# A change to a kernel

A Trainium2 kernel in raw Bass. Each change is traced through the code before it is run; then its result is given, and at the end why.

## The inputs

From the reference program:

~~~python
kernel_name = 'mk_conv_seq_d4_conv_nchw16_r4_045031'
~~~

The reference program's inputs, by name, type and shape:

~~~text
x: float32 [16, 16, 32, 32]
L0_conv_pn_g: float32 [1024]
L0_conv_pn_b: float32 [1024]
L0_conv_Wqk_p: float32 [1024, 2048]
L0_conv_Wv_p: float32 [1024, 1024]
L0_conv_conv_p_w: float32 [128, 1, 3, 3]
L0_conv_conv_p_b: float32 [128]
L0_conv_Wout_p: float32 [1024, 1024]
L0_conv_pln_g: float32 [1024]
L0_conv_pln_b: float32 [1024]
L0_conv_Wqk_w: float32 [1024, 2048]
L0_conv_wn_g: float32 [16384]
L0_conv_wn_b: float32 [16384]
L0_conv_Wv_w: float32 [16384, 1024]
L0_conv_conv_w_w: float32 [128, 1, 3, 3]
L0_conv_conv_w_b: float32 [128]
L0_conv_Wout_w: float32 [1024, 16384]
L1_conv_w1: float32 [16, 16, 3, 3]
L1_conv_b1: float32 [16]
L1_conv_w2: float32 [16, 16, 3, 3]
L1_conv_b2: float32 [16]
L2_conv_w1: float32 [16, 16, 3, 3]
L2_conv_b1: float32 [16]
L2_conv_w2: float32 [16, 16, 3, 3]
L2_conv_b2: float32 [16]
L3_conv_alpha_param: float32 []
L3_conv_beta_param: float32 []
~~~

## The kernel

This version passes the check below. Parts that the changes do not touch are left out, as marked.

~~~python
from contextlib import ExitStack
import concourse.bass as bass
from concourse import mybir
F32 = mybir.dt.float32
ALU = mybir.AluOpType
ACT = mybir.ActivationFunctionType
AX = mybir.AxisListType
P = 128
B, C, S = 16, 16, 32
HEADS = 8
PS = 8
PPW = S // PS
TOK = B * PPW * PPW
PD = PS * PS * C
WD = S * S * C
DH = PD // HEADS
KC = PD // P
TT = TOK // P
NBLK = TT * HEADS
BL = B // TT
G = 4
RG = S // G
WP = S + 2
ROWF = WP * B
ROW = S * B
NSLOT = 4
SLOTF = KC * 1024
HALFF = SLOTF // 2
PREFIX = ["q", "V0", "V1", "V2", "V3", "V4", "k", "V5", "V6", "V7", "v", "wq", "V8", "V9", "wk", "V10", "o",
          "V11", "V12", "V13", "V14", "V15"]
NV = WD // P // KC
NO = WD // 1024
STEPS = 10
NCH = 4
CC = C // NCH
EARLY = 24
SLOTS = STEPS * NCH
LOOP_FROM = NCH + 3
LOOPS = (SLOTS + 1 - LOOP_FROM) // NCH
LOOP_END = LOOP_FROM + NCH * LOOPS
LN_EPS, D_EPS, DT = 1e-5, 1e-6, 0.01
LN2 = 0.6931471805599453
NCONV = 4
WS = 2
EDGES = (0, 6, 12, 18, 24, 28, 32)
SLOTS_OF = tuple(e // WS for e in EDGES[1:])
WAVES = len(SLOTS_OF)
NPIECE = 4
QUAD = 32
# ... lines 50 to 58 left out
def halo_rows(eng, copy, shifts, w, layer, source, waits, halo_sem):
    a_, b_ = columns(w, layer)
    src, halo = source
# ... lines 62 to 65 left out
    for dw in shifts:
        copy(halo[dw * QUAD:(dw + 1) * QUAD, 1:G, at], cols(slice(P - QUAD, P), 0, G - 1, dw)).then_inc(halo_sem, 1)
    for n, dw in enumerate(shifts):
        eng.wait_ge(halo_sem, (w * NCONV + layer) * 2 * len(shifts) + n + 1)
        copy(halo[dw * QUAD:dw * QUAD + C, 0:G - 1, at], cols(slice(0, C), 1, G, dw)).then_inc(halo_sem, 1)
def parts(x):
    return [(2, S)] if x < NCH - 1 else [(2, S // 2 + 1), (S // 2 + 1, S)]
def early_columns(half):
    return (EARLY, S) if half else (0, EARLY)
def conv_done(w, layer):
# ... lines 76 to 82 stand in the diff
    _at += _w
NPARAM = _at
UX = ((1, "SV"), (-1, "-SV"))
UY = ((0, "2DV"), (1, "DV"), (-1, "DV"))
UXY = ((2, "DS"), (1, "2DS"), (-1, "-2DS"), (-2, "-DS"))
UYY = ((0, "6DD"), (1, "4DD"), (-1, "4DD"), (2, "DD"), (-2, "DD"))
UXX = ((0, "-2SS"), (2, "SS"), (-2, "SS"))
# ... lines 90 to 100 stand in the diff
        def sem(name):
            return ctx.enter_context(nc.semaphore(name))
        ring = sb("ring", NSLOT * SLOTF)
        prm = sb("prm", NPARAM)
        ones = sb("ones", P)
        xw = sb("xw", P * B + B)
        xa = sb("xa", G * ROWF)
        reg_a = sb("reg_a", 2048)
# ... lines 109 to 113 left out
        reg_g = sb("reg_g", 2048)
        small = sb("small", 896)
        bank = ctx.enter_context(nc.psum_tensor("bank", [P, 8, 512], F32))
        def par(name):
            a, b = COL[name]
            return prm[:, a:b]
        ident = par("ident")
        slot = [ring[:, r * SLOTF:(r + 1) * SLOTF].rearrange("p (k n) -> p k n", k=KC) for r in range(NSLOT)]
        half = [ring[:, r * HALFF:(r + 1) * HALFF].rearrange("p (k n) -> p k n", k=KC) for r in range(2 * NSLOT)]
# ... lines 123 to 134 left out
        xa4 = xa[:, :].rearrange("p (g w b) -> p g w b", g=G, b=B)
# ... lines 136 to 146 left out
        logit, lmax, wexp, wwt, omd, fct, line, ds, nds = (sm(2) for _ in range(9))
        eps_ln = sm(1)
        dst = sm(TOK // 4)
        dt_ab, five_ab, ten_ab = (sm(2) for _ in range(3))
        neg_b, mid = (sm(1) for _ in range(2))
# ... lines 152 to 176 stand in the diff
        def halo_waits(w, layer):
            if layer == 0:
# ... lines 179 to 182 left out
        def arena(cols):
            la[0] += cols
            return ring[:, la[0] - cols:la[0]]
        u = [reg_a[:, x * ROWF:(x + 1) * ROWF] for x in range(3)] + [reg_g[:, 0:ROWF]]
        u3 = lambda c: u[c].rearrange("p (w b) -> p w b", b=B)
# ... lines 188 to 210 stand in the diff
        k1 = len(PREFIX)
        thin_kinds = [kind for kind in PREFIX if kind[0] in "Vw"]
        U_W = 2 * (max(thin_kinds.index("wq"), thin_kinds.index("wk")) + 1)
        U_V = 2 * len(thin_kinds)
        U_ALL = U_V + 2 * NO
        def released(k, h):
            kind = PREFIX[k] if k < k1 else None
# ... lines 218 to 221 left out
            return pe["slot_used"], 2 * (thin_kinds.index(kind) if kind else len(thin_kinds) + k - k1) + h + 1
        @block.sync
# ... lines 224 to 242 stand in the diff
                        src = contiguous(wv_w[int(kind[1:])], h)
                    sp.dma_start(half[2 * (k % NSLOT) + h], src).then_inc(ld_half[2 * (k % NSLOT) + h], 16)
            for s_ in range(NO - 1):
                r = (k1 + s_) % NSLOT
                for h in range(2):
                    sp.wait_ge(*released(k1 + s_ - NSLOT, h))
                    sp.dma_start(half[2 * r + h], contiguous(wout_w[s_], h)).then_inc(ld_half[2 * r + h], 16)
            r = (k1 + NO - 1) % NSLOT
            for n in range(NPIECE):
                if n % 2 == 0:
                    sp.wait_ge(*released(k1 + NO - 1 - NSLOT, n // 2))
# ... lines 254 to 287 stand in the diff
                    at_ = slice(0 if a_ == 2 else (a_ - 1) * B, ROW if b_ == S else (b_ - 1) * B)
                    sp.dma_start(out[x * P:(x + 1) * P, at_], x3[:, x, at_]).then_inc(st_out, 16)
            sp.wait_ge(st_out, 16 * (NCH + 1))
        @block.tensor
        def _(te):
# ... lines 293 to 295 left out
            def project_t(k, first, between={}):
                for h in range(HEADS):
# ... lines 298 to 304 left out
                    for c in range(KC):
                        if first == 0 and h == 0:
                            te.wait_ge(ac["fl"], c + 1)
                        ins = te.matmul(bank[:, 4 + n % 2, (h % 2) * TOK:(h % 2 + 1) * TOK],
# ... lines 309 to 312 left out
            def thin(k, lhs, b_, n0, start, stop, pieces=False, inside=None):
                for c in range(KC):
# ... lines 315 to 320 left out
                    for j in range(4):
                        ins = te.matmul(bank[32 * j:32 * j + 32, b_, n0:n0 + 256], lhs(c),
# ... lines 323 to 409 left out
            for n in range(4):
# ... lines 411 to 415 left out
                for c in range(HEADS):
                    ins = te.matmul(bank[:, 4 + n % 2, :], pf_t[:, t * HEADS + c, :],
# ... lines 418 to 424 left out
            def conv(w, layer):
                a_, b_ = columns(w, layer)
                src, halo = halo_source(layer)
# ... lines 428 to 443 left out
                te.wait_ge(ve["halo"], 4 * (w * NCONV + layer + 1))
                te.matmul(out_(0, G - 1), hmats[0:6 * C, layer, :], halo[0:6 * C, 0:G - 1, a_ * B:b_ * B],
                          start=False, stop=True, skip_group_check=True)
                te.matmul(out_(G - 1, G), hmats[0:6 * C, layer + NCONV, :], halo[0:6 * C, G - 1, a_ * B:b_ * B],
                          start=False, stop=True, skip_group_check=True).then_inc(pe["conv"], 1)
            for s_ in range(NO):
# ... lines 450 to 512 stand in the diff
                              start=True, stop=True).then_inc(pe["edge"], 1)
        @block.vector
        def _(v):
            n_order = [0]
            def then(ins):
                n_order[0] += 1
                ins.then_inc(ve["order"], 1)
                v.wait_ge(ve["order"], n_order[0])
# ... lines 521 to 528 left out
            for w2 in range(2):
                ins = v.tensor_reduce(reg_g[:, w2 * 256:(w2 + 1) * 256],
# ... lines 531 to 650 left out
            v.wait_ge(po["zero"], 1)
            for t in range(TT):
                tr = reg_b[:, 1024 * (1 - t):1024 * (2 - t)].rearrange("p (w n) -> p w n", n=32)
                then(v.transpose(tr, rows[:, t, :].rearrange("p (r w c) -> p w r c", r=2, w=S)))
# ... lines 655 to 660 stand in the diff
                then(v.tensor_scalar(w0[:, h * P:(h + 1) * P], wv_s[:, h * P:(h + 1) * P], nds[:, h:h + 1], None, ALU.mult))
            then(v.transpose(t1, wv_s))
            then(v.transpose(t2, w0))
            r3 = lambda a: a.rearrange("p (k b) -> p k b", b=2 * B)
            cb = lambda n: par(n).unsqueeze(2).to_broadcast([P, KC, 2 * B])
            then(v.tensor_tensor(r3(t1), r3(t1), cb("cw_w"), ALU.mult))
# ... lines 667 to 672 stand in the diff
                xv = xa4[:, :, 1 + a_:1 + b_, :]
                v.scalar_tensor_tensor(
                    xv, bank[:, layer % 2, 0:G * (b_ - a_) * B].rearrange("p (g w b) -> p g w b", g=G, b=B),
                    par("conv_b")[:, layer:layer + 1], xv, ALU.add, ALU.add).then_inc(ve["conv"], 1)
# ... lines 677 to 682 left out
            v.tensor_tensor(mid, five_ab[:, 0:1], five_ab[:, 1:2], ALU.add).then_inc(ve["scales"], 1)
            def halo_and_conv(w, layer):
                halo_rows(v, v.tensor_copy, (1, 2), w, layer, halo_source(layer), halo_waits(w, layer), ve["halo"])
                if layer % 2:
                    conv(w, layer)
            for s_ in range(NO):
# ... lines 689 to 692 left out
                v.wait_ge(pe["slot_used"], U_V + 2 * (s_ + 1))
                tr = reg_b[:, 1024 + 256 * m:1024 + 256 * (m + 1)]
                v.transpose(tr, bank[:, 4 + m, 0:256]).then_inc(ve["bank_turn"], 1)
                v.wait_ge(ve["bank_turn"], s_ + NSLOT + 1)
                xv = xa4[:, :, 1 + WS * s_:1 + WS * (s_ + 1), :]
                got = tr.rearrange("p (g w b) -> p g w b", g=G, b=2 * B)[:, :, :, 0:B]
# ... lines 699 to 749 stand in the diff
                x3c = x3[:, x, :].rearrange("p (w b) -> p w b", b=B)
                for n, (a_, b_) in enumerate(parts(x)):
                    v.wait_ge(pe["edge"], x + n + 1)
                    got = bank[:, EDGE_BANK[x] + n, 0:(b_ - a_) * B].rearrange("p (w b) -> p w b", b=B)
                    inner = x3c[:, a_ - 1:b_ - 1, :]
                    v.scalar_tensor_tensor(inner, got, 0.7, inner, ALU.mult, ALU.add).then_inc(ve["fin"], 1)
                    w0, w1 = (0 if a_ == 2 else S - 1), (S if b_ == S else 1)
                    step, from_ = max(w1 - w0 - 1, 1), (b_ - a_ - 1 if a_ > 2 else 0)
# ... lines 758 to 769 left out
        def _(a):
# ... lines 771 to 826 left out
            for w, layer in CONV_ORDER:
# ... lines 828 to 832 left out
                a.wait_ge(pe["conv"], w * NCONV + layer + 1)
                a.activation(xb4[:, :, 1 + a_:1 + b_, :],
                             bank[:, layer % 2, 0:G * (b_ - a_) * B].rearrange("p (g w b) -> p g w b", g=G, b=B),
                             ACT.Relu, bias=par("conv_b")[:, layer:layer + 1]).then_inc(ac["conv"], 1)
            def slot_step(k, q, new, old):
# ... lines 838 to 874 stand in the diff
                slot_step(k, k % 2, True, k > 1)
            with a.Fori(1, LOOPS + 1) as i:
# ... lines 877 to 881 left out
        def _(p):
            p.memset(xa[:, :], 0.0).then_inc(po["zero"], 1)
            p.wait_ge(pe["scores"], 4)
            p.memset(reg_d[:, :], 0.0).then_inc(po["zero"], 1)
# ... lines 886 to 941 stand in the diff
    dv = np.eye(S, k=1) - np.eye(S, k=-1)
    edge = np.eye(S)
    edge[0], edge[S - 1] = edge[1], edge[S - 2]
    ops = {"SV": sv / 8, "DV": dv / 8, "SS": sv @ sv / 64, "DS": dv @ sv / 64, "DD": dv @ dv / 64}
# ... lines 946 to 952 stand in the diff
    import concourse.bacc as bacc
    from concourse.bass_utils import run_bass_kernel_spmd
# ... lines 955 to 957 left out
    x8 = x.reshape(TT, BL, C, PPW, PS, PPW, PS)
    d["x_patch"] = x8.transpose(4, 6, 2, 0, 5, 3, 1).reshape(P, KC * TOK)
# ... lines 960 to 966 stand in the diff
    d["wout_w"] = by_slot.transpose(6, 0, 2, 1, 4, 3, 7, 5, 8).reshape(NO, P, SLOTF)
# ... lines 968 to 975 stand in the diff
    cols = {
        "pn_g": L0["pn_g"].reshape(P, KC), "pn_b": L0["pn_b"].reshape(P, KC),
# ... lines 978 to 982 left out
        "conv_b": np.tile(conv_b.T, (RG, 1)),
        "alpha": np.broadcast_to(a["L3_conv_alpha_param"].reshape(1, 1), (P, 1)),
# ... lines 985 to 1002 stand in the diff
    y = r.results[0]["out"].reshape(C, S, S, B)
    return np.ascontiguousarray(y.transpose(3, 0, 1, 2))
~~~

## The check

Each version is built for the chip and then run in the instruction-level simulator with its race detector on. The run must end, and the outputs must be finite and agree with the reference within bounds. A version can fail by a data race, a semaphore race, a deadlock, NaN or inf, wrong values, a read of memory that it has not written, or a refusal by the build. The simulator fills memory that was never written with NaN and refuses most reads of bytes that still belong to an earlier tile.

## Change 1, to the kernel above

~~~diff
--- before.py
+++ after.py
@@ -76,7 +76,7 @@
     return w * NCONV // 2 + layer // 2 + 1
 PARAMS = [("pn_g", KC), ("pn_b", KC), ("pln_g", KC), ("pln_b", KC), ("wn_g", P), ("wn_b", P),
           ("cp_w", 9), ("cp_b", 1), ("cw_w", KC), ("cw_b", KC), ("conv_b", NCONV), ("alpha", 1), ("beta", 1),
-          ("ident", P), ("mask", P), ("pool", P)]
+          ("ident", P), ("mask", P), ("pool", P), ("even", 1), ("odd", 1)]
 COL, _at = {}, 0
 for _n, _w in PARAMS:
     COL[_n] = (_at, _at + _w)
@@ -90,11 +90,13 @@
 MATS = ["SV", "-SV", "DV", "2DV", "SS", "-2SS", "DS", "2DS", "-2DS", "-DS", "DD", "4DD", "6DD"]
 NF = (S - 2) * B
 EDGE_BANK = (3, 4, 0, 1)
-NVM = 2 * len(MATS) * S
+MIXED, OUTER, STEP = 2, 3, 7
+ONE, MINUS_TWO, ALPHA, BETA = range(2 * len(MATS), 2 * len(MATS) + 4)
+NVM = (BETA + 1) * S
 TURNS = NCH - 1
-U_PIECES = 1 + 2 * TURNS
+SEL = 2 * S - RG
 def build(nc, x_patch, x_window, x_conv, params, wqk_p, wv_p, wout_p, wqk_w, wv_w, wout_w,
-          conv_band, conv_halo, vmats, edge, image, out):
+          conv_band, conv_halo, vmats, edge, select, image, out):
     with ExitStack() as ctx:
         def sb(name, cols):
             return ctx.enter_context(nc.sbuf_tensor(name, [P, cols], F32))
@@ -152,25 +154,29 @@
         wft = sm(KC * 2 * B)
         ld_patch, ld_prm, ld_win, ld_img = sem("ld_patch"), sem("ld_prm"), sem("ld_win"), sem("ld_img")
         ld_half = [sem(f"ld_half{r}") for r in range(2 * NSLOT)]
-        ld_band, ld_vm, ld_edge = sem("ld_band"), sem("ld_vm"), sem("ld_edge")
+        ld_band, ld_vm, ld_edge, ld_sel = sem("ld_band"), sem("ld_vm"), sem("ld_edge"), sem("ld_sel")
         pe = {n: sem("pe_" + n) for n in (
             "slot_used", "patch_mean", "patch_var", "win_mean", "pool", "win_var", "pl_mean", "pl_var", "qkv",
-            "scores", "vt", "pt", "attn", "out", "ds", "conv", "fld1", "fld2", "fldxy", "edge")}
+            "scores", "vt", "pt", "attn", "out", "ds", "conv", "fld1", "fld2", "fldxy", "step", "hn", "edge", "chunk")}
         ve = {n: sem("ve_" + n) for n in (
             "order", "consts", "patch_centred", "fl", "pool_sums", "win_sums", "win_centred", "win_sq_sums", "xw", "pl_sums",
             "pl_sq_sums", "pln", "negmax", "prob", "pf", "dsl", "stage", "conv", "bank_turn", "img",
-            "clip1", "clipxy", "clip2", "slope", "outer", "cross", "kh", "diff", "clipd", "u", "scales", "fin", "halo")}
+            "clip1", "clipxy", "clip2", "slope", "outer", "khk", "khh", "clipd", "u", "scales", "mats", "fin", "halo", "u_in", "band")}
         ac = {n: sem("ac_" + n) for n in (
             "order", "patch_sq", "patch_std", "fl", "win_sq", "win_std", "pl_std", "qkv", "vt", "exp", "pt", "rows",
-            "wwk", "wv", "conv", "p2", "sqr", "sqxy", "lnw", "psq", "w15", "lnd", "inv", "end_k", "up_h", "ends", "x3", "halo")}
-        po = {n: sem("po_" + n) for n in ("zero", "bandz", "padz", "cxy", "m", "num", "absum", "hn", "pad")}
-        st_image = [sem(f"st_image{h}") for h in range(2)]
-        ld_u, ld_turn = [sem(f"ld_u{c}") for c in range(NCH)], [sem(f"ld_turn{c}") for c in range(NCH)]
+            "wwk", "wv", "conv", "p2", "sqr", "sqxy", "lnw", "psq", "w15", "lnk", "lnh", "invk", "invh", "low_h", "clip_h", "x3",
+            "halo", "u_in")}
+        po = {n: sem("po_" + n) for n in ("zero", "bandz", "padz", "cxy", "m", "num", "cross", "clip_k", "pad")}
+        st_image, ld_u = sem("st_image"), [sem(f"ld_u{c}") for c in range(NCH)]
+        ld_turn = [[sem(f"ld_turn{t}_{c}") for c in range(NCH)] for t in range(1, NCH)]
         ld_last, st_out = [sem(f"ld_last{n}") for n in range(NPIECE)], sem("st_out")
         block = ctx.enter_context(nc.Block())
         CB = (RG + 2) * C
         bands = reg_c[:, 0:3 * NCONV * CB].rearrange("p (m n) -> p m n", n=CB)
         hmats = xw[:, 0:2 * NCONV * P].rearrange("p (m n) -> p m n", n=P)
+        NB, NH = 3 * NCONV * 3 * C, NCONV * C
+        band_in, halo_in = reg_g[:, 0:NB], reg_g[0:6 * C, NB:NB + NH].rearrange("p (m n) -> p m n", n=C)
+        band_of = [reg_g[:, 640 + n * NB:640 + (n + 1) * NB] for n in range(2)]
         halo_of = {0: reg_e[:, :].rearrange("p (g n) -> p g n", g=G), 1: reg_f[:, :].rearrange("p (g n) -> p g n", g=G)}
         def halo_source(layer):
             return (xa4, halo_of[0]) if layer % 2 == 0 else (xb4, halo_of[1])
@@ -188,23 +194,20 @@
         x3 = arena(NCH * ROW).rearrange("p (x n) -> p x n", x=NCH)
         edge_m = arena(P)
         dual = lambda cols: [arena(cols) for _ in range(2)]
-        vm = arena(NVM)
+        vm, sel = arena(NVM), arena(C * SEL)
         turned = arena(TURNS * NCH * ROWF).rearrange("p (t c n) -> p t c n", t=TURNS, c=NCH)
         u_in = lambda c: u[c][:, B:(S + 1) * B]
-        fld = dual(5 * NF)
-        p2, cxy, mxy, slope = dual(NF), dual(NF), dual(NF), dual(NF)
-        ab, abs_ = dual(2 * NF), dual(NF)
-        num = dual(2 * NF)
-        lnw, den = dual(NF), dual(2 * NF)
-        kh = dual(2 * NF)
-        end_k, up_h, sqm = dual(NF), dual(NF), dual(NF)
+        u_half = lambda c, half: u[c][:, B + early_columns(half)[0] * B:B + early_columns(half)[1] * B]
+        f01, f34, mix = dual(2 * NF), dual(2 * NF), dual(NF)
+        p2, cxy, cross, mxy, sqm, num, slope, lnw = (dual(NF) for _ in range(8))
+        ab, den, inv_h, kh = dual(2 * NF), dual(2 * NF), dual(NF), dual(2 * NF)
+        clip_k, low_h, clip_h = dual(NF), dual(NF), dual(NF)
         assert la[0] <= NSLOT * SLOTF
         def bank_set(q):
             return 5 - 5 * q
-        def fields_in(q, n, m=1):
-            return bank[:, bank_set(q) + n:bank_set(q) + n + m, 0:NF]
-        def mat(name, first, quad):
-            n = MATS.index(name) + (0 if first else len(MATS))
+        def pair(q):
+            return bank[:, bank_set(q):bank_set(q) + 2, 0:NF]
+        def mat(n, quad):
             return vm[quad * QUAD:(quad + 1) * QUAD, n * S:(n + 1) * S]
         def half_ready(eng, k, h):
             eng.wait_ge(ld_half[2 * (k % NSLOT) + h], 16 * (k // NSLOT + 1))
@@ -224,19 +227,17 @@
         def _(sp):
             sp.dma_start(reg_a[:, :], x_patch).then_inc(ld_patch, 16)
             sp.dma_start(xw[:, 0:P * B], x_window).then_inc(ld_win, 16)
-            columns_of = lambda w, h: w[:, :, h * PD // 2:(h + 1) * PD // 2]
             contiguous = lambda w, h: w[:, h * HALFF:(h + 1) * HALFF].rearrange("p (k n) -> p k n", k=KC)
             for k, kind in enumerate(PREFIX):
                 for h in range(2):
                     if k >= NSLOT:
                         sp.wait_ge(*released(k - NSLOT, h))
                     if kind in ("q", "k"):
-                        n0 = 0 if kind == "q" else PD
-                        src = columns_of(wqk_p.rearrange("(p k) n -> p k n", k=KC)[:, :, n0:n0 + PD], h)
+                        src = contiguous(wqk_p[("q", "k").index(kind)], h)
                     elif kind == "v":
-                        src = columns_of(wv_p.rearrange("(p k) n -> p k n", k=KC), h)
+                        src = contiguous(wv_p, h)
                     elif kind == "o":
-                        src = columns_of(wout_p.rearrange("(h d) n -> d h n", d=DH), h)
+                        src = contiguous(wout_p, h)
                     elif kind in ("wq", "wk"):
                         src = contiguous(wqk_w[("wq", "wk").index(kind)], h)
                     else:
@@ -254,34 +255,30 @@
                 sp.dma_start(ring[:, r * SLOTF + n * SLOTF // NPIECE:r * SLOTF + (n + 1) * SLOTF // NPIECE],
                              wout_w[NO - 1, :, n * SLOTF // NPIECE:(n + 1) * SLOTF // NPIECE]).then_inc(ld_last[n], 16)
             sp.wait_ge(pe["slot_used"], U_ALL)
-            sp.dma_start(vm, vmats).then_inc(ld_vm, 16)
+            sp.dma_start(vm[:, 0:ALPHA * S], vmats).then_inc(ld_vm, 16)
+            sp.dma_start(sel, select).then_inc(ld_sel, 16)
             sp.dma_start(edge_m, edge).then_inc(ld_edge, 16)
-            def pieces(t):
-                cut_ = QUAD * t
-                return [(cut_, P, 0)] + ([(0, cut_, P - cut_)] if t else [])
-            def move_image(half):
-                w0, w1 = early_columns(half)
-                to = image[half].rearrange("(c g r) n -> c g r n", c=C, g=G)
-                for r in range(RG):
-                    sp.dma_start(to[:, :, r, :], xa4[r * C:(r + 1) * C, :, 1 + w0:1 + w1, :]).then_inc(st_image[half], 16)
-                sp.wait_ge(st_image[half], 16 * RG)
-                for x in range(NCH):
-                    for t in range(NCH):
-                        whole = u[x] if t == 0 else turned[:, t - 1, x, :]
-                        for p0, p1, from_ in pieces(t):
-                            sp.dma_start(whole[p0:p1, (1 + w0) * B:(1 + w1) * B],
-                                         image[half][x * P + from_:x * P + from_ + p1 - p0, :]).then_inc(ld_u[x], 16)
-            sp.wait_ge(po["padz"], 3)
+            sp.wait_ge(po["padz"], 2)
             sp.wait_ge(ve["conv"], conv_done(WAVES - 2, NCONV - 1))
-            move_image(0)
-            sp.wait_ge(ve["conv"], conv_done(WAVES - 1, NCONV - 1))
-            move_image(1)
+            to = image.rearrange("(c g r) n -> c g r n", c=C, g=G)
+            for r in range(RG):
+                sp.dma_start(to[:, :, r, :], xa4[r * C:(r + 1) * C, :, 1:1 + EARLY, :]).then_inc(st_image, 16)
+            sp.wait_ge(st_image, 16 * RG)
+            for x in range(NCH):
+                sp.dma_start(u_half(x, 0), image[x * P:(x + 1) * P, :]).then_inc(ld_u[x], 16)
+            def turn(c):
+                for t in range(1, NCH):
+                    cut_ = QUAD * t
+                    sp.dma_start(turned[cut_:P, t - 1, c, :], u[c][0:P - cut_, :]).then_inc(ld_turn[t - 1][c], 16)
+                    sp.dma_start(turned[0:cut_, t - 1, c, :], u[c][P - cut_:P, :]).then_inc(ld_turn[t - 1][c], 16)
+            for c in range(NCH):
+                sp.wait_ge(ld_u[c], 16)
+                sp.wait_ge((ve if c % 2 else ac)["u_in"], c // 2 + 1)
+                turn(c)
             with sp.Fori(1, STEPS) as i:
                 for c in range(NCH):
                     sp.wait_ge(po["pad"], i * NCH + (c + 1 - NCH))
-                    for t in range(1, NCH):
-                        for p0, p1, from_ in pieces(t):
-                            sp.dma_start(turned[p0:p1, t - 1, c, :], u[c][from_:from_ + p1 - p0, :]).then_inc(ld_turn[c], 16)
+                    turn(c)
             for x in range(NCH):
                 for n, (a_, b_) in enumerate(parts(x)):
                     sp.wait_ge(ve["fin"], 2 * (x + n + 1))
@@ -450,63 +447,110 @@
                 i, m = s_ // NSLOT, s_ % NSLOT
                 te.wait_ge(ve["bank_turn"], s_ + 1)
                 if s_ == SLOTS_OF[0]:
-                    te.wait_ge(ld_band, 16 * (RG + 9))
+                    te.wait_ge(ve["band"], 2 * G + 3)
                 if s_ in CONV_AHEAD:
                     conv(*CONV_AHEAD[s_])
                 thin(k1 + s_, lambda c: wft[:, c * 2 * B:(c + 1) * 2 * B], 4 + m, 0, True, True, s_ == NO - 1, CONV_INSIDE.get(s_))
                 for w, layer in CONV_AFTER.get(s_, ()):
                     conv(w, layer)
             te.wait_ge(ve["bank_turn"], NO + NSLOT)
+            te.wait_ge(ld_sel, 16)
             te.wait_ge(ve["conv"], conv_done(WAVES - 1, NCONV - 1))
-            def product(dst, c, t, first, terms, n):
+            for x in range(NCH):
+                for g in range(G):
+                    for j in range(CC):
+                        from_ = (x * CC + j) * SEL + (G - 1 - g) * RG
+                        ins = te.matmul(bank[QUAD * j:QUAD * (j + 1), 4 + x, 0:(S - EARLY) * B], sel[:, from_:from_ + S],
+                                        xa4[:, g, 1 + EARLY:1 + S, :], start=(g == 0), stop=(g == G - 1), skip_group_check=True)
+                ins.then_inc(pe["chunk"], 1)
+            def stencil(field, c, t, first, terms, n):
                 off, m = terms[n]
-                image_ = (u[c] if t == 0 else turned[:, t - 1, c, :]).rearrange("p (w b) -> p w b", b=B)
+                m = MATS.index(m) + (0 if first else len(MATS))
+                whole = (u[c] if t == 0 else turned[:, t - 1, c, :]).rearrange("p (w b) -> p w b", b=B)
                 for j in range(NCH):
-                    i_ = (j + t) % NCH
-                    at_ = slice(QUAD * i_, QUAD * (i_ + 1))
-                    last = te.matmul(dst[QUAD * j:QUAD * (j + 1), 0:NF], mat(m, first, i_), image_[at_, 2 + off:S + off, :],
+                    at_ = slice(QUAD * ((j + t) % NCH), QUAD * ((j + t) % NCH + 1))
+                    last = te.matmul(bank[QUAD * j:QUAD * (j + 1), field, 0:NF], mat(m, (j + t) % NCH), whole[at_, 2 + off:S + off, :],
                                      start=(n == 0), stop=(n == len(terms) - 1), skip_group_check=True)
                 return last
-            def fields(k, c, first, i):
-                b1 = bank_set((c + 1) % 2)
-                reuse = not first or c >= 2
-                ux, uy, uxy, uyy, uxx = (bank[:, n, :] for n in (b1, b1 + 1, b1 + 2, 3, 4))
-                if reuse:
-                    te.wait_ge(ve["kh"], k - 2)
-                if not first or c:
-                    te.wait_ge(ve["clip2"], k - 1)
-                if not first:
-                    te.wait_ge(ld_turn[c], i * 16 * 2 * TURNS)
-                te.wait_ge(ld_u[c], 2 * 16 * U_PIECES)
-                for n in range(2):
-                    product(ux, c, 0, first, UX, n)
-                    product(uy, c, 1, first, UY, n)
-                    product(uyy, c, 2, first, UYY, n)
-                product(uxx, c, 0, first, UXX, 0)
-                product(uy, c, 1, first, UY, 2).then_inc(pe["fld1"], 1)
-                product(uyy, c, 2, first, UYY, 2)
-                if reuse:
-                    te.wait_ge(ve["u"], k - 2)
-                for n in range(2):
-                    product(uxx, c, 0, first, UXX, n + 1)
-                    ins = product(uyy, c, 2, first, UYY, n + 3)
-                    if n == 1:
-                        ins.then_inc(pe["fld2"], 1)
-                    product(uxy, c, 3, first, UXY, n)
-                product(uxy, c, 3, first, UXY, 2)
-                product(uxy, c, 3, first, UXY, 3).then_inc(pe["fldxy"], 1)
+            def add(to, m, from_, start, stop):
+                for j in range(NCH):
+                    at_ = slice(QUAD * j, QUAD * (j + 1))
+                    last = te.matmul(bank[at_, to, 0:NF], mat(m, j), from_[at_, :], start=start, stop=stop, skip_group_check=True)
+                return last
+            def slot_step(k):
+                q, n = k % 2, 1 - k % 2
+                i, c = (k - 1) // NCH, (k - 1) % NCH
+                first, new, old, older = i == 0, k <= SLOTS, 1 < k <= SLOTS + 1, k > 2
+                ux, uy, h_sum = bank_set(q), bank_set(q) + 1, bank_set(n) + 1
+                uxy, uyy, uxx = MIXED, OUTER, OUTER + 1
+                if new:
+                    if first:
+                        te.wait_ge(ld_u[c], 16)
+                        te.wait_ge(ac["u_in"], min(c // 2 + 1 + (c == 1), 2))
+                        te.wait_ge(ve["u_in"], min((c + 1) // 2 + (c == 2), 2))
+                    else:
+                        te.wait_ge(po["pad"], k - NCH)
+                    if older:
+                        te.wait_ge(ve["khk"], k - 2)
+                        te.wait_ge(ve["khh"], k - 2)
+                    stencil(ux, c, 0, first, UX, 0)
+                    te.wait_ge(ld_turn[0][c], 32 * (i + 1))
+                    stencil(uy, c, 1, first, UY, 0)
+                    stencil(ux, c, 0, first, UX, 1)
+                    stencil(uy, c, 1, first, UY, 1)
+                    te.wait_ge(ld_turn[1][c], 32 * (i + 1))
+                    if old:
+                        te.wait_ge(ve["clipxy"], k - 1)
+                    stencil(uxy, c, 2, first, UXY, 0)
+                if older:
+                    te.wait_ge(po["clip_k"], k - 2)
+                    if k > 3:
+                        te.wait_ge(ve["u"], k - 3)
+                    add(STEP, ALPHA, clip_k[q], True, False)
+                if new:
+                    stencil(uy, c, 1, first, UY, 2).then_inc(pe["fld1"], 1)
+                    stencil(uxy, c, 2, first, UXY, 1)
+                    te.wait_ge(ld_turn[2][c], 32 * (i + 1))
+                    if old:
+                        te.wait_ge(ve["clip2"], k - 1)
+                    stencil(uyy, c, 3, first, UYY, 0)
+                if older:
+                    te.wait_ge(ac["clip_h"], k - 2)
+                    add(STEP, BETA, clip_h[q], False, True).then_inc(pe["step"], 1)
+                if new:
+                    stencil(uxx, c, 1, first, UXX, 0)
+                    stencil(uxy, c, 2, first, UXY, 2)
+                    stencil(uyy, c, 3, first, UYY, 1)
+                if old:
+                    te.wait_ge(ve["outer"], k - 1)
+                    add(h_sum, ONE, ab[n][:, 0:NF], True, False)
+                if new:
+                    stencil(uxx, c, 1, first, UXX, 1)
+                    stencil(uxy, c, 2, first, UXY, 3).then_inc(pe["fldxy"], 1)
+                    stencil(uyy, c, 3, first, UYY, 2)
+                if old:
+                    add(h_sum, ONE, ab[n][:, NF:2 * NF], False, False)
+                if new:
+                    stencil(uxx, c, 1, first, UXX, 2)
+                    stencil(uyy, c, 3, first, UYY, 3)
+                if old:
+                    te.wait_ge(po["cross"], k - 1)
+                    add(h_sum, MINUS_TWO, cross[n], False, True).then_inc(pe["hn"], 1)
+                if new:
+                    stencil(uyy, c, 3, first, UYY, 4).then_inc(pe["fld2"], 1)
             te.wait_ge(ld_vm, 16)
-            for c in range(NCH):
-                fields(c + 1, c, True, None)
-            for i in range(1, STEPS):
-                for c in range(NCH):
-                    fields(i * NCH + (c + 1), c, False, i)
+            te.wait_ge(ve["mats"], 2)
+            for k in range(1, SLOTS + 2):
+                slot_step(k)
             te.wait_ge(ld_edge, 16)
             for x in range(NCH):
+                if x == NCH - 1:
+                    slot_step(SLOTS + 2)
                 if x < 2:
                     te.wait_ge(ve["clip2"], SLOTS)
                 else:
-                    te.wait_ge(ve["kh"], SLOTS - 1)
+                    te.wait_ge(ve["khk"], SLOTS - 1)
+                    te.wait_ge(ve["khh"], SLOTS - 1)
                 te.wait_ge(ve["u"], SLOTS - NCH + x + 1)
                 for n, (a_, b_) in enumerate(parts(x)):
                     te.matmul(bank[:, EDGE_BANK[x] + n, 0:(b_ - a_) * B], edge_m, u[x][:, a_ * B:b_ * B],
@@ -655,6 +699,20 @@
                 then(v.tensor_tensor(tr, tr, kb(dst[:, t * 32:(t + 1) * 32], S), ALU.mult))
                 xv = xa4[:, :, 1:S + 1, t * BL:(t + 1) * BL].rearrange("p g w b -> p w g b")
                 v.tensor_tensor(xv, xv, tr.rearrange("p w (g b) -> p w g b", b=BL), ALU.add).then_inc(ve["img"], 1)
+            v.wait_ge(ld_band, 32)
+            v.wait_ge(po["bandz"], 1)
+            for n, which in enumerate(("even", "odd")):
+                then(v.tensor_scalar(band_of[n], band_in, par(which), None, ALU.mult))
+            for n in range(2):
+                taps = band_of[n].rearrange("p (m n) -> p m n", n=3 * C)
+                for j in range(G):
+                    q0, r = j * QUAD, 2 * j + n
+                    o = bands[q0:q0 + QUAD, :, r * C:(r + 3) * C]
+                    if n:
+                        v.wait_ge(ve["band"], j + 1)
+                        v.tensor_tensor(o, o, taps[q0:q0 + QUAD], ALU.add).then_inc(ve["band"], 1)
+                    else:
+                        v.tensor_copy(o, taps[q0:q0 + QUAD]).then_inc(ve["band"], 1)
             v.wait_ge(ac["wv"], 1)
             wv_s, w0, t1, t2 = (reg_b[:, 256 * n:256 * n + 256] for n in range(4))
             for h in range(2):
@@ -667,6 +725,10 @@
             then(v.tensor_tensor(r3(t1), r3(t1), cb("cw_b"), ALU.add))
             v.wait_ge(ve["img"], TT)
             v.tensor_tensor(wft, t1, t2, ALU.add).then_inc(ve["bank_turn"], NSLOT)
+            v.wait_ge(po["bandz"], 2)
+            for o, which in ((hmats[0:6 * C, 0:NCONV, P - C:P], "even"), (hmats[0:6 * C, 0:NCONV, 0:C], "odd"),
+                             (hmats[0:6 * C, NCONV:, 0:C], "odd")):
+                v.tensor_scalar(o, halo_in, par(which)[0:6 * C], None, ALU.mult).then_inc(ve["band"], 1)
             def conv(w, layer):
                 a_, b_ = columns(w, layer)
                 v.wait_ge(pe["conv"], w * NCONV + layer + 1)
@@ -699,51 +761,49 @@
                 v.tensor_tensor(xv, xv, got, ALU.add).then_inc(ve["stage"], 1)
                 for w, layer in CONV_AFTER.get(s_, ()):
                     halo_and_conv(w, layer)
-            def f(par_, n, m=1):
-                return fld[par_][:, n * NF:(n + m) * NF]
             def slot_step(k, q, c, new, old, older, first=False, done=()):
                 n = 1 - q
-                mixed = lambda s_: fields_in(s_, 2)[:, 0, :]
                 two = lambda a_: a_.rearrange("p (x n) -> p x n", x=2)
+                step = bank[:, STEP, 0:NF]
+                if new:
+                    v.wait_ge(pe["fld1"], k)
+                    v.tensor_scalar(two(f01[q]), pair(q), 10.0, -10.0, ALU.min, ALU.max).then_inc(ve["clip1"], 1)
                 if older:
-                    v.wait_ge(ve["diff"], k - 2)
-                    v.tensor_scalar(mixed(q), mixed(q), mid, DT, ALU.subtract, ALU.min).then_inc(ve["clipd"], 1)
-                if older:
+                    v.wait_ge(pe["step"], k - 2)
+                    v.tensor_scalar(step, step, five_ab[:, 1:2], DT, ALU.subtract, ALU.min).then_inc(ve["clipd"], 1)
                     v.wait_ge(ve["clipd"], k - 2)
                     if first and k - 2 <= NCH:
                         v.wait_ge(ac["x3"], k - 2)
                     inner = u[c][:, 2 * B:S * B]
-                    v.scalar_tensor_tensor(inner, mixed(q), -DT, inner, ALU.max, ALU.add).then_inc(ve["u"], 1)
-                if new:
-                    v.wait_ge(pe["fld1"], k)
-                    v.tensor_scalar(two(f(q, 0, 2)), fields_in(q, 0, 2), 10.0, -10.0, ALU.min, ALU.max).then_inc(ve["clip1"], 1)
+                    v.scalar_tensor_tensor(inner, step, -DT, inner, ALU.max, ALU.add).then_inc(ve["u"], 1)
                 if old:
                     v.wait_ge(po["num"], k - 1)
-                    v.wait_ge(po["hn"], k - 1)
-                    v.wait_ge(ac["inv"], k - 1)
-                    v.tensor_tensor(two(kh[n]), two(num[n]), fields_in(n, 0, 2), ALU.mult).then_inc(ve["kh"], 1)
+                    v.wait_ge(ac["invk"], k - 1)
+                    v.tensor_tensor(kh[n][:, 0:NF], num[n], pair(n)[:, 0, :], ALU.mult).then_inc(ve["khk"], 1)
+                if new:
+                    v.wait_ge(pe["fldxy"], k)
+                    v.tensor_scalar(mix[q], bank[:, MIXED, 0:NF], 10.0, -10.0, ALU.min, ALU.max).then_inc(ve["clipxy"], 1)
+                if old:
+                    v.wait_ge(pe["hn"], k - 1)
+                    v.wait_ge(ac["invh"], k - 1)
+                    v.tensor_tensor(kh[n][:, NF:2 * NF], pair(n)[:, 1, :], inv_h[n], ALU.mult).then_inc(ve["khh"], 1)
                 for x in done:
                     finish(x)
                 if new:
                     v.wait_ge(pe["fld2"], k)
-                    v.tensor_scalar(two(f(q, 3, 2)), bank[:, 3:5, 0:NF], 10.0, -10.0, ALU.min, ALU.max).then_inc(ve["clip2"], 1)
-                    v.wait_ge(pe["fldxy"], k)
-                    v.tensor_scalar(mixed(q), mixed(q), 10.0, -10.0, ALU.min, ALU.max).then_inc(ve["clipxy"], 1)
+                    v.tensor_scalar(two(f34[q]), bank[:, OUTER:OUTER + 2, 0:NF], 10.0, -10.0, ALU.min, ALU.max).then_inc(ve["clip2"], 1)
+                    v.wait_ge(ac["p2"], k)
                     v.wait_ge(ac["sqr"], k)
-                    v.scalar_tensor_tensor(slope[q], fields_in(q, 1)[:, 0, :], 1.0, p2[q],
-                                           ALU.add, ALU.add).then_inc(ve["slope"], 1)
+                    v.scalar_tensor_tensor(slope[q], pair(q)[:, 1, :], 1.0, p2[q], ALU.add, ALU.add).then_inc(ve["slope"], 1)
                     v.wait_ge(ve["clip2"], k)
-                    v.scalar_tensor_tensor(two(ab[q]), fields_in(q, 0, 2), 1.0, two(f(q, 3, 2)),
-                                           ALU.add, ALU.mult).then_inc(ve["outer"], 1)
-                if old:
-                    v.wait_ge(ac["ends"], k - 1)
-                    v.scalar_tensor_tensor(mixed(n), end_k[n], ten_ab[:, 0:1], mixed(n),
-                                           ALU.min, ALU.add).then_inc(ve["diff"], 1)
-                if new:
-                    v.wait_ge(po["cxy"], k)
-                    v.wait_ge(ve["clipxy"], k)
-                    v.wait_ge(ac["sqxy"], k)
-                    v.scalar_tensor_tensor(cxy[q], cxy[q], -2.0, mixed(q), ALU.mult, ALU.mult).then_inc(ve["cross"], 1)
+                    v.scalar_tensor_tensor(two(ab[q]), pair(q), 1.0, two(f34[q]), ALU.add, ALU.mult).then_inc(ve["outer"], 1)
+            v.wait_ge(ld_vm, 16)
+            for n, m in enumerate((ALPHA, BETA)):
+                v.tensor_scalar(vm[:, m * S:(m + 1) * S], vm[:, ONE * S:(ONE + 1) * S], dt_ab[:, n:n + 1], None, ALU.mult).then_inc(ve["mats"], 1)
+            v.wait_ge(po["padz"], 2)
+            for x in range(1, NCH, 2):
+                v.wait_ge(pe["chunk"], x + 1)
+                v.tensor_copy(u_half(x, 1), bank[:, 4 + x, 0:(S - EARLY) * B]).then_inc(ve["u_in"], 1)
             v.wait_ge(ve["scales"], 1)
             def finish(x):
                 v.wait_ge(ac["x3"], x + 1)
@@ -838,37 +898,37 @@
                 n = 1 - q
                 if new:
                     a.wait_ge(ve["clip1"], k)
-                    a.activation(p2[q], fld[q][:, 0:NF], ACT.Square).then_inc(ac["p2"], 1)
-                    a.activation(fields_in(q, 0, 2), fld[q][:, 0:2 * NF].rearrange("p (x n) -> p x n", x=2),
-                                 ACT.Square).then_inc(ac["sqr"], 1)
+                    a.activation(p2[q], f01[q][:, 0:NF], ACT.Square).then_inc(ac["p2"], 1)
+                    a.activation(pair(q), f01[q].rearrange("p (x n) -> p x n", x=2), ACT.Square).then_inc(ac["sqr"], 1)
+                    a.wait_ge(ve["clipxy"], k)
+                    a.activation(sqm[q], mix[q], ACT.Square).then_inc(ac["sqxy"], 1)
                 if old:
-                    a.wait_ge(ve["kh"], k - 1)
-                    a.activation(up_h[n], kh[n][:, NF:2 * NF], ACT.Relu, bias=5.0, scale=-1.0).then_inc(ac["up_h"], 1)
-                    a.activation(end_k[n], kh[n][:, 0:NF], ACT.Relu, bias=five_ab[:, 0:1],
-                                 scale=dt_ab[:, 0:1]).then_inc(ac["end_k"], 1)
-                    a.wait_ge(ac["up_h"], k - 1)
-                    a.wait_ge(ac["end_k"], k - 1)
-                    a.activation(fields_in(n, 2)[:, 0, :], up_h[n], ACT.Relu, bias=ten_ab[:, 1:2],
-                                 scale=neg_b).then_inc(ac["ends"], 1)
+                    a.wait_ge(ve["khh"], k - 1)
+                    a.activation(low_h[n], kh[n][:, NF:2 * NF], ACT.Relu, bias=5.0, scale=-1.0).then_inc(ac["low_h"], 1)
+                    a.wait_ge(ac["low_h"], k - 1)
+                    a.activation(clip_h[n], low_h[n], ACT.Relu, bias=10.0, scale=-1.0).then_inc(ac["clip_h"], 1)
                 if new:
-                    a.wait_ge(ve["clipxy"], k)
-                    a.activation(sqm[q], fields_in(q, 2)[:, 0, :], ACT.Square).then_inc(ac["sqxy"], 1)
                     a.wait_ge(ve["slope"], k)
                     a.activation(lnw[q], slope[q], ACT.Ln, bias=D_EPS).then_inc(ac["lnw"], 1)
                     a.activation(den[q][:, 0:NF], slope[q], ACT.Square).then_inc(ac["psq"], 1)
                     a.wait_ge(ac["lnw"], k)
                     a.activation(den[q][:, NF:2 * NF], lnw[q], ACT.Exp, bias=LN2, scale=1.5).then_inc(ac["w15"], 1)
                     a.wait_ge(ac["psq"], k)
+                    a.activation(den[q][:, 0:NF], den[q][:, 0:NF], ACT.Ln, bias=D_EPS).then_inc(ac["lnk"], 1)
                     a.wait_ge(ac["w15"], k)
-                    a.activation(den[q], den[q], ACT.Ln, bias=D_EPS).then_inc(ac["lnd"], 1)
-                if not new:
-                    return
-                a.wait_ge(ve["outer"], k)
-                a.wait_ge(ac["lnd"], k)
-                a.activation(fields_in(q, 0, 2), den[q].rearrange("p (x n) -> p x n", x=2), ACT.Exp,
-                             scale=-1.0).then_inc(ac["inv"], 1)
+                    a.activation(den[q][:, NF:2 * NF], den[q][:, NF:2 * NF], ACT.Ln, bias=D_EPS).then_inc(ac["lnh"], 1)
+                    a.wait_ge(ve["outer"], k)
+                    a.wait_ge(ac["lnk"], k)
+                    a.activation(pair(q)[:, 0, :], den[q][:, 0:NF], ACT.Exp, scale=-1.0).then_inc(ac["invk"], 1)
+                    a.wait_ge(ac["lnh"], k)
+                    a.activation(inv_h[q], den[q][:, NF:2 * NF], ACT.Exp, scale=-1.0).then_inc(ac["invh"], 1)
+            a.wait_ge(po["padz"], 2)
+            for x in range(0, NCH, 2):
+                a.wait_ge(pe["chunk"], x + 1)
+                a.activation(u_half(x, 1), bank[:, 4 + x, 0:(S - EARLY) * B], ACT.Copy).then_inc(ac["u_in"], 1)
             for x in range(NCH):
-                a.wait_ge(ld_u[x], 2 * 16 * U_PIECES)
+                a.wait_ge(ld_u[x], 16)
+                a.wait_ge((ve if x % 2 else ac)["u_in"], x // 2 + 1)
                 a.activation(x3[:, x, :], u_in(x), ACT.Copy, scale=0.3).then_inc(ac["x3"], 1)
             a.wait_ge(ve["scales"], 1)
             for k in range(1, LOOP_FROM):
@@ -886,56 +946,38 @@
             p.wait_ge(ve["img"], TT)
             p.memset(bands, 0.0).then_inc(po["bandz"], 1)
             p.wait_ge(po["bandz"], 1)
-            for r in range(RG):
-                p.dma_start(bands[r * C:(r + 1) * C, :, r * C:(r + 3) * C],
-                            conv_band.rearrange("c (m n) -> c m n", n=3 * C)).then_inc(ld_band, 16)
+            p.dma_start(band_in, conv_band).then_inc(ld_band, 16)
+            p.dma_start(reg_g[0:6 * C, NB:NB + NH], conv_halo).then_inc(ld_band, 16)
             p.wait_ge(pe["slot_used"], U_V)
             p.memset(hmats, 0.0).then_inc(po["bandz"], 1)
-            p.wait_ge(po["bandz"], 2)
-            halo_src = conv_halo.rearrange("c (s m n) -> c s m n", s=2, n=C)
-            for dw in range(3):
-                q0, shift = dw * QUAD, slice(dw * C, (dw + 1) * C)
-                p.dma_start(hmats[q0 + C:q0 + 2 * C, 0:NCONV, 0:C], halo_src[shift, 0]).then_inc(ld_band, 16)
-                p.dma_start(hmats[q0 + C:q0 + 2 * C, NCONV:, 0:C], halo_src[shift, 0]).then_inc(ld_band, 16)
-                p.dma_start(hmats[q0:q0 + C, 0:NCONV, P - C:P], halo_src[shift, 1]).then_inc(ld_band, 16)
             p.memset(reg_e[:, :], 0.0).then_inc(po["zero"], 1)
             p.wait_ge(ve["pf"], 4)
             p.memset(reg_f[:, :], 0.0).then_inc(po["zero"], 1)
             p.memset(reg_a[:, :], 0.0).then_inc(po["padz"], 1)
+            p.wait_ge(ve["band"], 2 * G + 3)
             p.memset(reg_g[:, :], 0.0).then_inc(po["padz"], 1)
-            p.wait_ge(pe["slot_used"], U_ALL)
-            p.memset(turned.rearrange("p t c (w b) -> p (t c) w b", b=B)[:, :, 0:S + 2:S + 1, :], 0.0).then_inc(po["padz"], 1)
-            p.wait_ge(ac["halo"], 2 * WAVES * NCONV)
-            p.wait_ge(ve["halo"], 4 * WAVES * NCONV)
-            def slot_step(k, q, new, old, border=None):
-                n = 1 - q
-                if old:
-                    p.wait_ge(po["absum"], k - 1)
-                    p.wait_ge(ve["cross"], k - 1)
-                    p.tensor_tensor(num[n][:, NF:2 * NF], abs_[n], cxy[n], ALU.add).then_inc(po["hn"], 1)
-                if new:
+            for k in range(1, SLOTS + 3):
+                q, n = k % 2, 1 - k % 2
+                if k <= SLOTS:
                     p.wait_ge(ve["clip1"], k)
-                    p.tensor_tensor(cxy[q], fld[q][:, 0:NF], fld[q][:, NF:2 * NF], ALU.mult).then_inc(po["cxy"], 1)
-                if new:
+                    p.tensor_tensor(cxy[q], f01[q][:, 0:NF], f01[q][:, NF:2 * NF], ALU.mult).then_inc(po["cxy"], 1)
+                if 1 < k <= SLOTS + 1:
+                    p.wait_ge(ve["khk"], k - 1)
+                    p.tensor_scalar(clip_k[n], kh[n][:, 0:NF], 5.0, -5.0, ALU.min, ALU.max).then_inc(po["clip_k"], 1)
+                if 2 < k <= SLOTS - 2:
+                    p.wait_ge(ve["u"], k - 2)
+                    image_ = u3((k - 3) % NCH)
+                    p.tensor_tensor(image_[:, 1:S + 1:S - 1, :], image_[:, 2:S:S - 3, :],
+                                    ones[:, 0:2 * B].rearrange("p (x b) -> p x b", x=2), ALU.mult).then_inc(po["pad"], 1)
+                if k <= SLOTS:
                     p.wait_ge(ve["clip2"], k)
-                    p.tensor_tensor(mxy[q], fld[q][:, 3 * NF:4 * NF], fld[q][:, 4 * NF:5 * NF], ALU.mult).then_inc(po["m"], 1)
-                if border is not None:
-                    p.wait_ge(ve["u"], k - 2)
-                    inner = u3(border)[:, 2:S:S - 3, :]
-                    p.tensor_tensor(u3(border)[:, 1:S + 1:S - 1, :], inner, ones[:, 0:2 * B].rearrange("p (x b) -> p x b", x=2), ALU.mult).then_inc(po["pad"], 1)
-                if new:
+                    p.tensor_tensor(mxy[q], f34[q][:, 0:NF], f34[q][:, NF:2 * NF], ALU.mult).then_inc(po["m"], 1)
+                    p.wait_ge(ve["clipxy"], k)
+                    p.wait_ge(po["cxy"], k)
+                    p.tensor_tensor(cross[q], cxy[q], mix[q], ALU.mult).then_inc(po["cross"], 1)
+                    p.wait_ge(ac["sqxy"], k)
                     p.wait_ge(po["m"], k)
-                    p.wait_ge(ac["sqxy"], k)
-                    p.tensor_tensor(num[q][:, 0:NF], mxy[q], sqm[q], ALU.subtract).then_inc(po["num"], 1)
-                    p.wait_ge(ve["outer"], k)
-                    p.tensor_tensor(abs_[q], ab[q][:, 0:NF], ab[q][:, NF:2 * NF], ALU.add).then_inc(po["absum"], 1)
-            for k in range(1, LOOP_FROM):
-                slot_step(k, k % 2, True, k > 1, (k - 3) % NCH if k > 2 else None)
-            with p.Fori(1, LOOPS + 1) as i:
-                for m in range(NCH):
-                    slot_step(i * NCH + (m + 3), (m + 3) % 2, True, True, m % NCH)
-            for k in range(LOOP_END, SLOTS + 2):
-                slot_step(k, k % 2, k <= SLOTS, True, (k - 3) % NCH if k + 2 <= SLOTS else None)
+                    p.tensor_tensor(num[q], mxy[q], sqm[q], ALU.subtract).then_inc(po["num"], 1)
     return nc
 def vertical_operators(np):
     sv = np.eye(S) * 2 + np.eye(S, k=1) + np.eye(S, k=-1)
@@ -946,7 +988,7 @@
     def op(name):
         factor = name[:-2]
         return {"": 1, "-": -1}.get(factor) or int(factor), ops[name[-2:]]
-    mats = [(op(n)[0] * op(n)[1]).T for n in MATS] + [(op(n)[0] * op(n)[1] @ edge).T for n in MATS]
+    mats = [(op(n)[0] * op(n)[1]).T for n in MATS] + [(op(n)[0] * op(n)[1] @ edge).T for n in MATS] + [np.eye(S), -2 * np.eye(S)]
     return (np.tile(np.concatenate(mats, 1), (NCH, 1)).astype(np.float32), np.kron(np.eye(CC), edge.T).astype(np.float32))
 def kernel(**inputs):
     import numpy as np
@@ -960,7 +1002,9 @@
     d["x_window"] = x.transpose(2, 3, 1, 0).reshape(P, P * B)
     d["x_conv"] = x.reshape(B, C, G, RG, S).transpose(3, 1, 2, 4, 0).reshape(P, G * ROW)
     L0 = {k[len("L0_conv_"):]: v for k, v in a.items() if k.startswith("L0_conv_")}
-    d["wqk_p"], d["wv_p"], d["wout_p"] = L0["Wqk_p"], L0["Wv_p"], L0["Wout_p"]
+    d["wqk_p"] = L0["Wqk_p"].reshape(P, KC, 2, 2, PD // 2).transpose(2, 0, 3, 1, 4).reshape(2, P, SLOTF)
+    d["wv_p"] = L0["Wv_p"].reshape(P, KC, 2, PD // 2).transpose(0, 2, 1, 3).reshape(P, SLOTF)
+    d["wout_p"] = L0["Wout_p"].reshape(HEADS, DH, 2, PD // 2).transpose(1, 2, 0, 3).reshape(P, SLOTF)
     d["wqk_w"] = L0["Wqk_w"].reshape(32, 4, KC, 2, PD).transpose(3, 1, 0, 2, 4).reshape(2, P, SLOTF)
     d["wv_w"] = L0["Wv_w"].reshape(P, NV, SLOTF).transpose(1, 0, 2)
     by_slot = L0["Wout_w"].reshape(4, KC, 32, G, 4, 2, NO, WS, C)
@@ -968,8 +1012,8 @@
     by_quadrant = lambda t: np.broadcast_to(t.reshape(1, 4, 32).transpose(0, 2, 1)[:, :, None, :], (4, 32, 2, 4)).reshape(P, KC)
     conv_w = np.stack([a[f"L{l}_conv_w{i}"] for l in (1, 2) for i in (1, 2)])
     conv_b = np.stack([a[f"L{l}_conv_b{i}"] for l in (1, 2) for i in (1, 2)])
-    d["conv_band"] = conv_w[:, :, :, ::-1, :].transpose(2, 0, 4, 3, 1).reshape(C, 3 * NCONV * 3 * C)
-    d["conv_halo"] = conv_w[:, :, :, 0::2, :].transpose(4, 2, 3, 0, 1).reshape(3 * C, 2 * NCONV * C)
+    d["conv_band"] = np.tile(conv_w[:, :, :, ::-1, :].transpose(2, 0, 4, 3, 1).reshape(C, 3 * NCONV * 3 * C), (RG, 1))
+    d["conv_halo"] = conv_w[:, :, :, 2::-2, :].transpose(4, 3, 2, 0, 1).reshape(6 * C, NCONV * C)
     tok = np.arange(P)
     rows = tok // 4
     pooled_at = np.arange(P) % 32
@@ -985,18 +1029,21 @@
         "beta": np.broadcast_to(a["L3_conv_beta_param"].reshape(1, 1), (P, 1)),
         "ident": np.eye(P, dtype=np.float32),
         "mask": np.where(tok[:, None] % BL == tok[None] % BL, 0.0, -1e30).astype(np.float32),
+        "even": (tok // C % 2 == 0).astype(np.float32)[:, None], "odd": (tok // C % 2).astype(np.float32)[:, None],
         "pool": (((rows // 4)[:, None] * 4 + (tok % 4)[:, None]) == pooled_at[None]).astype(np.float32) / 16,
     }
     d["params"] = np.concatenate([cols[n] for n, _ in PARAMS], 1)
     d["vmats"], d["edge"] = vertical_operators(np)
+    row_of = (np.arange(SEL)[None] - (S - RG) == np.arange(RG)[:, None]).astype(np.float32)
+    d["select"] = np.einsum("rs,ck->rcks", row_of, np.eye(C, dtype=np.float32)).reshape(P, C * SEL)
     nc = bacc.Bacc("TRN2", target_bir_lowering=False, num_devices=1)
     arrays, args = {}, []
     for n in ("x_patch", "x_window", "x_conv", "params", "wqk_p", "wv_p", "wout_p", "wqk_w", "wv_w", "wout_w",
-              "conv_band", "conv_halo", "vmats", "edge"):
+              "conv_band", "conv_halo", "vmats", "edge", "select"):
         arrays[n] = np.ascontiguousarray(d[n])
         assert arrays[n].dtype == np.float32, n
         args.append(nc.dram_tensor(n, arrays[n].shape, F32, kind="ExternalInput").ap())
-    args.append([nc.dram_tensor(f"image{h}", (C * S, n * B), F32).ap() for h, n in enumerate((EARLY, S - EARLY))])
+    args.append(nc.dram_tensor("image", (C * S, EARLY * B), F32).ap())
     args.append(nc.dram_tensor("out", (NCH * P, ROW), F32, kind="ExternalOutput").ap())
     build(nc, *args)
     r = run_bass_kernel_spmd(nc, [arrays], core_ids=[0])
~~~

### Trace

1. Hunks, in order.
   - PARAMS gains `even`, `odd`; constants MIXED=2, OUTER=3, STEP=7 and ONE..BETA=26..29; NVM=960, SEL=56; a new `select` input.
   - Semaphores: `ld_sel`, pe `step/hn/chunk`, ve `khk/khh/mats/u_in/band`, ac `u_in` and others, `ld_turn` per (t,c). `band_in`, `halo_in`, `band_of` lie in reg_g.
   - Arena layout; sp weight loads, one early image and `turn`; te chunk matmuls and unrolled slots.
   - v band building, slots and chunk copies; a slots; p loads, memsets and an unrolled loop; host arrays.

2. Arena, as it is close to `NSLOT * SLOTF` = 32768 columns. x3 2048, edge 128, vm 960, sel 896, turned 6528: 10560. f01 and f34 3840, mix 960, eight duals 7680, ab/den/inv_h/kh 6720, the last three 2880: 22080. The sum of the printed arenas is 32640, so the assert holds by 128 columns (the start of `la` is left out). prm grows by 8 bytes; the whole SBUF total cannot be formed.

3. Weights. `Wqk_p.reshape(P, KC, 2, 2, 512).transpose(2,0,3,1,4)` gives (q/k, p, half, k, n), which `contiguous` splits into h, k, n. wv_p matches, and wout_p is d, half, h, n. These equal the old strided views.

4. Bands. conv_band is tiled 8 times, one copy per 16 partitions. Even copies go to columns of r=2j; then `tensor_tensor(o, o, taps...)` adds the odd copies at r=2j+1. Does the add disturb even rows? Their odd taps are zero, and the remaining columns were zeroed by the memset (`po["bandz"]` 1). r=7 ends at column 160=CB. Count: 8 band steps plus 3 for hmats make 11 = 2G+3, as te and p expect.

5. Halo. `2::-2` gives kh 2, 0, so row kw*32+0..15 holds kh=2 and goes under `even` to `P - C:P`; the odd rows hold kh=0 and go to `0:C`. The old DMAs put the same values there. v waits `bandz` 2 after the hmats memset.

6. reg_g. band data fill 0:640 and 640:1792, below 2048. p's memset of reg_g waits `ve["band"]` 11, after every read. The DMA in now waits only img, no longer U_V; whether a left-out reader of reg_g is still active cannot be settled from printed lines. p waits `ve["band"]` 11 only after the hmats memset that makes `bandz` 2, and its waits before that memset need nothing v does after its own `bandz` 2 wait, so no cycle appears.

7. Chunk selection. sel has a one at s-24=r; with offset (3-g)*8, output row m=r+8g, the image's row order. Channel x*4+j lands in quadrant j. All operands are initialised: xa by memset and conv, sel by `ld_sel`. Banks 4..7 follow `bank_turn` NO+NSLOT, so the thin transposes have finished.

8. When are those banks reused? k=1 writes banks 0..4: `ac["u_in"]`≥1 covers bank 4. k=2 uses 5 and 6: ac 2, ve 1. k=3 first uses STEP bank 7: ve is min(3//2+1,2)=2. Each reader has completed. The c=0 wait on ve is 0 and is trivially met.

9. turned. `turned[cut_:P]` from `u[c][0:P-cut_]` and the wrap piece put image quadrant j at (j+t)%4, as `at_` reads. Pads are copied whole from u, zeroed before `padz` 2, so the removed turned memset is replaced. Two DMAs per iteration give 32*(i+1). The next iteration waits for pad of that image, which follows u, step and all earlier te reads; mixed increments cannot meet an earlier wait.

10. Pads: p at k=3 makes pad 1 for image 0; te at k=5 waits pad 1. The last is k=38, pad 36, for sp's ninth iteration and c=3.

11. PSUM in slots, middle k=10: q=0, pair 5,6; the old slot 9 has pair 0,1. te writes h_sum bank 1 after `ve["outer"]` 9, when v's slope and outer reads are complete. a writes bank 0 after outer 9. khk reads bank 0, khh bank 1 after `pe["hn"]` 9. At k=11 te waits both khk and khh 9 before banks 0,1. MIXED waits clipxy, OUTER waits clip2, STEP waits u k-3. Is an accumulating bank cleared between? Each open group has its own bank, and the Trainium skill limits the first-matmul clear to the bank and written quadrants.

12. Row tiles: within one field, output quadrant j always comes from row quadrant (j+t)%4. The h_sum add uses row j, but uy's old data were consumed through v first. The row-tile collision that the Trainium skill (PSUM) warns of does not arise.

13. SBUF reuse. clip_k for slot s overwrites s-2 after khk s; that follows fld2 s, issued after the STEP adds of s-2, and matmuls complete in order. clip_h follows khh s likewise. cross s waits clip2 s, past te's read at s-1. f01 k follows fld1 k, which follows te's cross wait and v's sqr wait. mix, sqm, inv_h and ab are covered by num/cross/khh/hn chains. kh is protected by `pe["step"]` k-2 before khk.

14. Deadlock, k in the middle. te fld1 needs clip_k k-2 from p's previous trip, hence khk k-2 from v's trip k-1. v then awaits step k-2, needing clip_h k-2 from a's trip k-1. fldxy needs outer k-1; hn needs cross k-1; fld2 closes te's trip. p's pad waits u k-2, done by v before khk. No step waits on a later trip.

15. Ends. te 41 does step 39 and h_sum 40. Edges x=0..2 need u 37..39, all reached in v by its trip 41. `slot_step(SLOTS + 2)` precedes x=3, so v's trip 42 gets step 40. Bank 0 is free after khk 39; banks 1 and 2 after u 40. The left-out tail calls of v and a cannot be seen, but the old protocol also needed a trip 41 on a and a trip 42 on v.

16. Arithmetic. Old: dt_a*clip(k)+5dt_a plus dt_b*(clip(h)+5) minus both fives. New: ALPHA on the true clip, BETA on `Relu(10 - Relu(5-h))`, minus `five_ab[:, 1:2]`, provided five_ab is 5*dt, which the old code implies. ab sums (1+ux²)uyy + (1+uy²)uxx and -2*cross, with f34[0]=uyy in bank 3. Correct.

17. ALPHA/BETA matrices. v reads `dt_ab` before its `scales` wait. Its producer is left out; the intervening self-waits on later v increments (`ve["bank_turn"]`) order it if v wrote it. vm's DMA covers 28*32=896 columns and leaves these two alone; te waits `mats` 2.

18. Legality: p touches SBUF only; each v operation has at most one PSUM tensor; float biases of this kind already stand in the code (5.0, LN2).

19. No fault was found in printed lines. The riskiest access is te's h_sum rewrite of the uy bank while v and a use the pair; `te.wait_ge(ve["outer"], k - 1)` and the khh wait close it. Residual doubt lies in reg_g's left-out tenants and total space. The forecast is a pass.

Verdict before the run: it passes the check (chance of passing: 82 in 100).

### Result

The version passed the check. It also gave the right result on a Trainium2 chip.

## Why change 1 passed

A near version failed with a data race:

~~~text
RaceCondition: Single-core race (core 0)
WRITE(reg_a) without proper synchronization with prior op WRITE(reg_a) which is Pool instruction #13, but this WRITE is only synchronized with Pool instructions through #12.
Prior Instruction I-7518 :  PL Memset out=[dt.float32@reg_a_set:[[2048, 128], [1, 2048]]] mode=Const constant=0  update:S[po_padz]++1
Current Instruction I-7192 : ACT Activation wait:S[pe_chunk]>=1 out=[dt.float32@reg_a_set+400:[[2048, 128], [1, 128]]] in=[dt.float32@bank_set+2048:[[4096, 128], [1, 128]], 0, 1, 0] func=ActivationFunctionType.Copy  update:S[ac_u_in]++1
~~~

From that version to this one:

~~~diff
--- before.py
+++ after.py
@@ -541,8 +541,10 @@
             te.wait_ge(ld_vm, 16)
             te.wait_ge(ve["mats"], 2)
-            for k in range(1, SLOTS + 3):
+            for k in range(1, SLOTS + 2):
                 slot_step(k)
             te.wait_ge(ld_edge, 16)
             for x in range(NCH):
+                if x == NCH - 1:
+                    slot_step(SLOTS + 2)
                 if x < 2:
                     te.wait_ge(ve["clip2"], SLOTS)
@@ -779,6 +781,4 @@
                     v.wait_ge(ac["invk"], k - 1)
                     v.tensor_tensor(kh[n][:, 0:NF], num[n], pair(n)[:, 0, :], ALU.mult).then_inc(ve["khk"], 1)
-                for x in done:
-                    finish(x)
                 if new:
                     v.wait_ge(pe["fldxy"], k)
@@ -788,4 +788,6 @@
                     v.wait_ge(ac["invh"], k - 1)
                     v.tensor_tensor(kh[n][:, NF:2 * NF], pair(n)[:, 1, :], inv_h[n], ALU.mult).then_inc(ve["khh"], 1)
+                for x in done:
+                    finish(x)
                 if new:
                     v.wait_ge(pe["fld2"], k)
@@ -799,4 +801,5 @@
             for n, m in enumerate((ALPHA, BETA)):
                 v.tensor_scalar(vm[:, m * S:(m + 1) * S], vm[:, ONE * S:(ONE + 1) * S], dt_ab[:, n:n + 1], None, ALU.mult).then_inc(ve["mats"], 1)
+            v.wait_ge(po["padz"], 2)
             for x in range(1, NCH, 2):
                 v.wait_ge(pe["chunk"], x + 1)
@@ -920,4 +923,5 @@
                     a.wait_ge(ac["lnh"], k)
                     a.activation(inv_h[q], den[q][:, NF:2 * NF], ACT.Exp, scale=-1.0).then_inc(ac["invh"], 1)
+            a.wait_ge(po["padz"], 2)
             for x in range(0, NCH, 2):
                 a.wait_ge(pe["chunk"], x + 1)
~~~

The easiest place to break is the new direct evacuation of the last eight image columns into `u`. `u[0]` to `u[2]` lie in `reg_a` and `u[3]` in `reg_g`, and Pool zeroes both late with `p.memset(reg_a[:, :], 0.0)` and `p.memset(reg_g[:, :], 0.0)`. Before the change only sp's DMAs loaded these images, behind `sp.wait_ge(po["padz"], 3)`. Now ACT and the Vector engine write them too, and `pe["chunk"]` says only that the selection matmuls are done; those matmuls wait on `bank_turn`, `ld_sel` and `conv`, not on `padz`.

The lines that hold it are `a.wait_ge(po["padz"], 2)` and `v.wait_ge(po["padz"], 2)`: each memset adds one, so 2 means both have finished.

The near version lacked them. The other lines that differ move te's last `slot_step` and v's `finish(x)`; they add no wait on `padz`. The message names the pair: Pool Memset I-7518 and ACT Activation I-7192, which waits `S[pe_chunk]>=1` and is synchronized with Pool only through #12, while the memset is #13. Offset 400 is 16 + 24*16, the start of `u_half(0, 1)`; bank offset 2048 is 4*512, bank 4. So this is the copy of x=0. The Vector copies (x=1 in `reg_a`, x=3 in `reg_g`) had the same gap by the code; the message does not name them.

The rule is in the architecture page: engines are ordered only by semaphores.

The trace in hindsight. The forecast was right. The deciding access was not examined: step 8 follows the chunk copies for PSUM reuse only, step 9 uses `padz` 2 for the pads in `turned`, and step 19 calls the `h_sum` rewrite riskiest. No step sets the ACT and Vector writes of `u` against Pool's memsets.

Step 6 is false in "waits only img": `p.wait_ge(po["bandz"], 1)` stands between, and `pe["scores"]` 4 earlier in the same queue. The other numbers recount, including 32640 of 32768 columns and 36 pads.

Steps 6 (earlier users of `reg_g`), 15 (tail calls) and 17 (producer of `dt_ab`) rested on left-out lines. The pass settles these doubts and total space for the simulator; the chip's right result is one observation.

To carry over. When a change replaces part of a DMA load by engine copies into a buffer that another engine zeroes, check that each copying engine waits for that memset, itself or through a semaphore of an engine that has waited for it; a semaphore on the copied source does not order the destination if the engine that signals it has not waited for the memset.
